# A change to a kernel

A Trainium2 kernel in raw Bass. Each change is traced through the code before it is run; then its result is given, and at the end why.

## The inputs

From the reference program:

~~~python
kernel_name = 'mk_adaln_attn_ffn_d2_seqx_r8_8de148'
~~~

The reference program's inputs, by name, type and shape:

~~~text
x: float32 [16, 128, 128]
cond_1024: float32 [16, 128]
L0_attn_key: float32 [256, 2, 128]
L0_attn_value: float32 [256, 2, 128]
L0_attn_in_proj_weight: float32 [384, 128]
L0_attn_out_weight: float32 [128, 128]
L0_cond2_weight_matrix: float32 [256, 128]
L0_cond2_W_proj: float32 [128, 128]
L0_cond2_b_proj: float32 [128]
L0_ffn_W_fc: float32 [512, 128]
L0_ffn_b_fc: float32 [512]
L0_ffn_A_fc: float32 [16, 128]
L0_ffn_B_fc: float32 [512, 16]
L0_ffn_W_proj: float32 [128, 512]
L0_ffn_b_proj: float32 [128]
L0_ffn_A_proj: float32 [16, 512]
L0_ffn_B_proj: float32 [128, 16]
L1_cond_Wx: float32 [128, 128]
L1_cond_Wh: float32 [128, 128]
L1_cond_b: float32 [128]
L1_attn_w_a: float32 [128, 128]
L1_attn_w_x: float32 [128, 128]
L1_attn_w_out: float32 [128, 64]
L1_attn_mat_v_real: float32 [64, 64]
L1_attn_mat_v_imag: float32 [64, 64]
L1_attn_last_hidden_real: float32 [64]
L1_attn_last_hidden_imag: float32 [64]
L1_cond2_Wxz: float32 [128, 128]
L1_cond2_bxz: float32 [128]
L1_cond2_Whz: float32 [128, 128]
L1_cond2_bhz: float32 [128]
L1_cond2_Wxr: float32 [128, 128]
L1_cond2_bxr: float32 [128]
L1_cond2_Whr: float32 [128, 128]
L1_cond2_bhr: float32 [128]
L1_cond2_Wxh: float32 [128, 128]
L1_cond2_bxh: float32 [128]
L1_cond2_Whh: float32 [128, 128]
L1_cond2_bhh: float32 [128]
L1_cond2_Whq: float32 [128, 128]
L1_cond2_bhq: float32 [128]
L1_ffn_Win: float32 [128, 64]
L1_ffn_bin_: float32 [64]
L1_ffn_W1: float32 [64, 16]
L1_ffn_b1: float32 [64, 16]
L1_ffn_W2: float32 [64, 16]
L1_ffn_b2: float32 [64]
L1_ffn_Wout: float32 [64, 128]
L1_ffn_bout: float32 [128]
~~~

## The kernel

This version passes the check below. Parts that the changes do not touch are left out, as marked.

~~~python
from contextlib import ExitStack
import numpy as np
import concourse.bass as bass
import concourse.mybir as mybir
F32 = mybir.dt.float32
F16 = mybir.dt.float16
BF16 = mybir.dt.bfloat16
I32 = mybir.dt.int32
ACT = mybir.ActivationFunctionType
ALU = mybir.AluOpType
AX = mybir.AxisListType
B, T, D = 16, 128, 128
TOK = B * T
NH, HD = 16, 8
F = 512
FB = F // 128
R = 16
NI = 64
NK = 8
CT = 8
CH = CT * B
NCH = T // CT
TILE = 512
NT = TOK // TILE
HB = B // 2
NEWTON_PER_CHUNK = 3
RSQRT_MAGIC = float(0x5f3759df)
RSQRT_STEPS = 3
QMAX = 127.0
ROUND = 12582912.0
def bc(ap, axis, n):
    v = ap.unsqueeze(axis)
    return v.to_broadcast(list(v.shape[:axis]) + [n] + list(v.shape[axis + 1:]))
def build(nc, d, out):
    with ExitStack() as ctx:
        def sb(name, shape, dt=F32):
            return ctx.enter_context(nc.sbuf_tensor(name, shape, dt))
        def sem(name):
            return ctx.enter_context(nc.semaphore(name))
        psum = ctx.enter_context(nc.psum_tensor("psum", [128, 8, 512], F32))
        bank = [psum[:, i, :] for i in range(8)]
        x_all = sb("x_all", [128, TOK])
        cond = sb("cond", [128, B])
        w_qkv = sb("w_qkv", [128, 3, 128])
        w_o = sb("w_o", [128, 128])
        ident = sb("ident", [128, 128])
        ones = sb("ones", [128, 128])
        kmask = sb("kmask", [128, 8])
        vmask = sb("vmask", [128, 8])
        rep_f = sb("rep_f", [128, CT, 128])
        rep = sb("rep", [128, CT, 128], BF16)
        c2_w = sb("c2_w", [128, 3, 128])
        c2_b = sb("c2_b", [128, 1])
        w_ff = sb("w_ff", [128, 2, F])
        a_ff = sb("a_ff", [R, 128 + F])
        b_ff = sb("b_ff", [R, F + 128])
        bias_ff = sb("bias_ff", [128, FB + 1])
# ... lines 58 to 62 left out
        a_t = sb("a_t", [128, 128])
        a_n = sb("a_n", [128, 128])
# ... lines 65 to 73 left out
        w2 = sb("w2", [128, NK])
        b2 = sb("b2", [64, 1])
        w_y = sb("w_y", [128, 128])
# ... lines 77 to 92 stand in the diff
        psumr = sb("psumr", [128, NH])
        prec = sb("prec", [128, NH])
        pt_par = sb("pt_par", [128, 2, 2, CH])
        attn = sb("attn", [128, NH, HD])
        attn_t = sb("attn_t", [128, CH])
        xx = sb("xx", [128, 2, 128])
        dd = sb("dd", [128, 128])
        two_i = sb("two_i", [128, 128])
        fro = sb("fro", [128, 4])
        wabs = sb("wabs", [128, 2, F])
        wq = sb("wq", [128, 2, F])
        wq2 = sb("wq2", [128, 2, F])
        wmax = sb("wmax", [128, 2])
        wrow = sb("wrow", [2, 128])
        wtop = sb("wtop", [2, 1])
        wdiag = sb("wdiag", [2, 2])
        wscale = sb("wscale", [128, 2])
        wrem = sb("wrem", [128, 3, 2])
        winv = sb("winv", [128, 2])
        w_eff = sb("w_eff", [128, 2, F])
        u_c2 = sb("u_c2", [128, B])
        u_pr = sb("u_pr", [128, B])
# ... lines 115 to 121 left out
        c_hi = sb("c_hi", [128, B], F16)
        c_lo = sb("c_lo", [128, B], F16)
# ... lines 124 to 156 left out
        hg = sb("hg", [128, 2, CT, B])
        hg_hi = sb("hg_hi", [128, B], F16)
        hg_lo = sb("hg_lo", [128, B], F16)
        y_g = sb("y_g", [128, 2 * CH])
        s_ff = sb("s_ff", [128, 2 * CH])
# ... lines 162 to 172 stand in the diff
             "s_psub", "s_exp", "s_psum", "s_prec", "s_pt", "s_ptb", "s_pv", "s_att", "s_attt", "s_attc", "s_o",
             "s_res"))
        (n_t, n_d, n_x, n_ev) = (sem(n) for n in ("n_t", "n_d", "n_x", "n_ev"))
        (f_lg, f_lgc, f_fc, f_ge, f_pr, f_x) = (sem(n) for n in ("f_lg", "f_lgc", "f_fc", "f_ge", "f_pr", "f_x"))
        (split_w, split_b, split_c, r_mm, r_h16, r_h, r_low) = (
            sem(n) for n in ("split_w", "split_b", "split_c", "r_mm", "r_h16", "r_h", "r_low"))
        (a_mm, a_cp, a_sq, a_mag, a_y, a_yy, a_myy, a_den, a_inv, a_root, a_fac, a_a4, a_xc, a_roll, a_xn, u_mm, u_cp, s_init, s_m, s_red, s_s,
         y_mm, x_1, v_inv, v_out) = (sem(n) for n in (
             "a_mm", "a_cp", "a_sq", "a_mag", "a_y", "a_yy", "a_myy", "a_den", "a_inv", "a_root", "a_fac", "a_a4", "a_xc", "a_roll", "a_xn",
             "u_mm", "u_cp", "s_init", "s_m", "s_red", "s_s", "y_mm", "x_1", "v_inv", "v_out"))
        (g_rmm, g_zmm, g_cmm, g_rs, g_zs, g_oz, g_hs, g_rh16, g_rh, g_rlo, g_zhs, g_ps, g_h16, g_h, g_hlo) = (
            sem(n) for n in ("g_rmm", "g_zmm", "g_cmm", "g_rs", "g_zs", "g_oz", "g_hs", "g_rh16", "g_rh", "g_rlo",
                             "g_zhs", "g_ps", "g_h16", "g_h", "g_hlo"))
        (y_pe, y_cp, i_mm, i_cp, q_re, q_mm, q_x, w2_set, o_mm, g_mm, g_cp, stored) = (sem(n) for n in (
            "y_pe", "y_cp", "i_mm", "i_cp", "q_re", "q_mm", "q_x", "w2_set", "o_mm", "g_mm", "g_cp", "stored"))
# ... lines 188 to 202 stand in the diff
                             (w_out2[:, :], "w_out2"), (v_ri[:, :, :], "v_ri"), (h0_ri[:, :], "h0_ri"),
                             (w_gx[:, :, :], "w_gx"), (b_in4[:, :, :], "b_in4"), (w_q[:, :], "w_q"),
                             (b_q[:, :], "b_q"), (w_in[:, :], "w_in"), (b_in[:, :], "b_in"), (w1[:, :], "w1"),
                             (b1[:, :], "b1"), (w2[:, :], "w2"), (b2[:, :], "b2"), (w_y[:, :], "w_y"),
                             (b_y[:, :], "b_y")):
                sp.dma_start(dst, d[src]).then_inc(ld_l1, 16)
            with sp.Fori(0, NCH // 2) as p:
                sp.wait_ge(q_x, p + 1)
# ... lines 211 to 217 stand in the diff
            pool.memset(q_par[:, :, :, :], 0.0).then_inc(zeros_set, 1)
            pool.memset(pt_par[:, :, :, :], 0.0).then_inc(zeros_set, 1)
            pool.memset(vinv_r[:, :], 0.0).then_inc(zeros_set, 1)
            pool.memset(g_out[:, :, :, :], 0.0).then_inc(zeros_set, 1)
            pool.memset(vinv_i[:, :], 0.0).then_inc(zeros_set, 1)
            pool.memset(s_end[:, :, :], 0.0).then_inc(zeros_set, 1)
            pool.wait_ge(ld_att, ATT_LOADS)
            pool.tensor_copy(rep[:, :, :], rep_f[:, :, :]).then_inc(rep_set, 1)
            pool.wait_ge(ld_rec, 16)
# ... lines 227 to 232 stand in the diff
                if i:
                    pool.wait_ge(w2_set, 1)
                pool.tensor_tensor(w2_d[half, :, :], bc(ident[half, half], 1, NK), bc(w2[half, :], 2, 64),
                                   ALU.mult).then_inc(w2_set, 1)
# ... lines 237 to 240 left out
            pool.tensor_tensor(b_r1[:, :, :], b_in4[:, :, :], b_s[:, 0, :, :], ALU.subtract).then_inc(split_b, 1)
# ... lines 242 to 244 left out
            pool.tensor_tensor(b_s[:, 2, :, :], b_r1[:, :, :], b_s[:, 1, :, :], ALU.subtract).then_inc(split_b, 1)
        ZEROS = 7
        FFN_AT = ({0: (1,), 1: (2,), 2: (3, 4), 3: (5, 6), 4: (7,)}, {5: (0,)})
        RELU_AT = ({0: (5,), 1: (6,), 3: (7,)}, {4: (0,), 5: (1, 2), 6: (3, 4)})
        def gate(w, par):
# ... lines 250 to 281 stand in the diff
            def newton_x(n):
# ... lines 283 to 351 stand in the diff
                    pe.wait_ge(f_lgc, t - 1)
                pe.matmul(bank[t % 2][:, :], c2_w[:, 2, :], x_all[:, TILE * t:TILE * t + TILE],
                          start=True, stop=True).then_inc(f_lg, 1)
                pe.wait_ge(f_lgc, t + 1)
                for k in range(FB):
                    if t >= 1:
                        pe.wait_ge(f_ge, FB * (t - 1) + k + 1)
                    pe.matmul(bank[2 + k][:, :], w_eff[:, 0, 128 * k:128 * k + 128], logits[:, t % 2, :],
# ... lines 360 to 362 left out
                for k in range(FB):
                    pe.wait_ge(f_ge, FB * t + k + 1)
                    mm = pe.matmul(bank[6][:, :], w_eff[:, 1, 128 * k:128 * k + 128], g_ff[:, t % 2, k, :],
                                   start=(k == 0), stop=(k == FB - 1))
# ... lines 367 to 369 left out
            for k in range(2):
                mm = pe.matmul(bank[7][:, 128 * k:128 * k + 128], v_ri[:, k, :], w_out2[0:64, :],
# ... lines 372 to 378 left out
            def bias(ps, w, first):
# ... lines 380 to 422 left out
            def tick(k, par, rnn, front, scan, gru, y_, ffn, pair):
                c1, c2, c3, c4 = k - 1, k - 2, k - 3, k - 4
                odd = 1 - par
                for j in range(CT):
# ... lines 427 to 494 left out
                    if front and j == 7:
                        pe.wait_ge(a_xn, c1 + 1)
                        pe.matmul(bank[4][:, 256:384], vinv_i[:, :], xc[:, odd, 0:2, 0:CT, :],
                                  start=False, stop=True).then_inc(u_mm, 1)
                    if j == 7 and rnn is True and not (isinstance(k, int) and k == NCH - 1):
                        pe.wait_ge(r_h16, CT * k + CT)
                        rnn_in(k + 1, odd)
            pe.wait_ge(v_inv, 4)
            rnn_in(0, 0)
# ... lines 504 to 540 stand in the diff
                    if t >= 2 and k == 0:
                        act.wait_ge(f_pr, t - 1)
                    act.activation(g_ff[:, t % 2, k, :], bank[2 + k][:, :], ACT.Gelu,
                                   bias=bias_ff[:, k:k + 1]).then_inc(f_ge, 1)
            act.wait_ge(ld_l1, L1_LOADS)
# ... lines 546 to 549 left out
            def tick(k, par, rnn, front, scan, gru, y_, ffn, pair):
                c1, c2, c3, c4 = k - 1, k - 2, k - 3, k - 4
                odd = 1 - par
                for j in range(CT):
                    cols = slice(B * j, B * j + B)
                    if gru:
# ... lines 556 to 560 left out
                        act.activation(g_omz[:, :], gate(1, odd)[:, cols], ACT.Sigmoid,
                                       scale=-1.0).then_inc(g_oz, 1)
# ... lines 563 to 568 left out
                    if ffn and par == 0 and j == 5:
                        act.wait_ge(g_mm, pair + 1)
                        act.activation(g_s[:, :], bank[7][0:64, 0:2 * CH], ACT.Identity,
                                       bias=b2[:, 0:1]).then_inc(g_cp, 1)
                    if front and j in (4, 5, 6):
                        square_step(c1, j - 4)
                    if front and j == 7:
# ... lines 576 to 582 left out
                        act.activation(xc[:, odd, 0, 1:CT + 1, :], xc[:, odd, 2, 1:CT + 1, :], ACT.Copy,
                                       scale=-1.0).then_inc(a_xn, 1)
# ... lines 585 to 592 left out
                    if y_ and j == 2:
                        act.wait_ge(y_pe, c4 + 1)
                        act.activation(y_g[:, CH * par:CH * par + CH], bank[6][:, CH * par:CH * par + CH],
                                       ACT.Identity, bias=b_q[:, 0:1]).then_inc(y_cp, 1)
                    if front and j == 7:
                        act.wait_ge(u_mm, c1 + 1)
                        u = bank[4][:, 256:384].rearrange("p (c n) -> p n c", c=2)
                        act.activation(u_first[:, :, :], u[:, 0:HB, :], ACT.Copy)
                        act.activation(m3[:, 0:NI - HB, :, 2], u[:, HB:NI, :], ACT.Copy).then_inc(u_cp, 1)
                    if ffn and par == 1 and j == 4:
                        act.wait_ge(i_mm, pair + 1)
                        act.activation(s_ff[:, :], bank[7][:, 256:512], ACT.Identity,
                                       bias=b_in[:, 0:1]).then_inc(i_cp, 1)
                        act.wait_ge(i_cp, pair + 1)
                    if ffn:
                        for kk in RELU_AT[par].get(j, ()):
                            act.activation(relu[:, kk, :], s_ff[:, :], ACT.Relu, bias=b1[:, kk:kk + 1],
                                           scale=w1[:, kk:kk + 1]).then_inc(q_re, 1)
# ... lines 611 to 657 stand in the diff
            dve.scalar_tensor_tensor(wrem[:, 1, :], wrem[:, 0, :], -QMAX - 1, top, ALU.mult, ALU.add).then_inc(s_div, 1)
            dve.wait_ge(s_div, 2)
# ... lines 660 to 695 stand in the diff
                                         ALU.mult, ALU.add).then_inc(n_d, 1)
# ... lines 697 to 758 stand in the diff
                    dve.wait_ge(f_fc, FB * (t - 1))
                dve.tensor_tensor(by_b(logits[:, t % 2, :]), by_b(bank[t % 2][:, :]), bc(u_pr[:, :], 1, TILE // B),
                                  ALU.add).then_inc(f_lgc, 1)
                dve.wait_ge(f_pr, t + 1)
                xt = x_all[:, TILE * t:TILE * t + TILE]
                dve.scalar_tensor_tensor(xt, bank[6][:, :], bias_ff[:, FB:FB + 1], xt,
                                         ALU.add, ALU.add).then_inc(f_x, 1)
            dve.wait_ge(zeros_set, ZEROS)
            dve.wait_ge(n_ev, NEWTON_PER_CHUNK * NCH)
            dve.tensor_copy(vinv_r[0:64, 0:64], xx[0:64, 1, 0:64]).then_inc(v_inv, 1)
            dve.tensor_copy(vinv_r[64:128, 64:128], xx[64:128, 1, 64:128]).then_inc(v_inv, 1)
            dve.tensor_copy(vinv_i[0:64, 0:64], xx[0:64, 1, 64:128]).then_inc(v_inv, 1)
            dve.tensor_scalar(vinv_i[64:128, 64:128], xx[64:128, 1, 0:64], -1.0, None, ALU.mult).then_inc(v_inv, 1)
            dve.wait_ge(ld_l1, L1_LOADS)
# ... lines 773 to 835 left out
            def tick(k, par, rnn, front, scan, gru, y_, ffn, pair):
                c1, c2, c3, c4 = k - 1, k - 2, k - 3, k - 4
                odd = 1 - par
                for j in range(CT):
# ... lines 840 to 883 left out
                    if scan and j == 5:
                        dve.wait_ge(y_mm, c2 + 1)
                        x1 = x_all[:, bass.ds(c2 * CH, CH)]
                        dve.tensor_tensor(x1, bank[6][:, 0:CH], x1, ALU.add).then_inc(x_1, 1)
                    if front and j in (4, 5, 6):
                        rsqrt_y(c1, j - 4)
                    if front and j == 4:
                        a_inverse(c1)
                    if front and j == 6:
                        scan_inputs(c1, odd)
                    if front and j == 7:
                        a_quads(c1)
                    if ffn and par == 0 and j == 6:
                        dve.wait_ge(q_mm, pair + 1)
                        at = bass.ds(pair * 2 * CH, 2 * CH)
# ... lines 899 to 904 stand in the diff
             5 <= k <= NCH + 4, (k - 5) // 2)
    for k in range(5):
        one(k)
    with eng.Fori(0, NCH // 2 - 3) as i:
        tick(2 * i + 5, 1, True, True, True, True, True, True, i)
        tick(2 * i + 6, 0, True, True, True, True, True, True, i)
    for k in range(NCH - 1, NCH + 5):
        one(k)
# ... lines 913 to 969 left out
~~~

## The check

Each version is built for the chip and then run in the instruction-level simulator with its race detector on. The run must end, and the outputs must be finite and agree with the reference within bounds. A version can fail by a data race, a semaphore race, a deadlock, NaN or inf, wrong values, a read of memory that it has not written, or a refusal by the build. The simulator fills memory that was never written with NaN and refuses most reads of bytes that still belong to an earlier tile.

## Change 1, to the kernel above

~~~diff
--- before.py
+++ after.py
@@ -77,16 +77,16 @@
         b_y = sb("b_y", [128, 1])
         prod = sb("prod", [128, NT, TILE])
         wts = sb("wts", [128, TOK])
-        smax = sb("smax", [128, TILE // B])
-        ssum = sb("ssum", [128, TILE // B])
-        srec = sb("srec", [128, TILE // B])
+        smax = sb("smax", [128, NT, TILE // B])
+        ssum = sb("ssum", [128, NT, TILE // B])
+        srec = sb("srec", [128, NT, TILE // B])
         qin = sb("qin", [128, 2, CH])
         q_par = sb("q_par", [128, 2, 2, CH])
         kbd = sb("kbd", [128, 2, CT, 8, 16])
         v_s = sb("v_s", [128, 2, 3, 128], BF16)
         v_r1 = sb("v_r1", [128, 128])
         v_r2 = sb("v_r2", [128, 128])
-        vbd = sb("vbd", [128, CT * 2, 8, 8])
+        vbd = sb("vbd", [128, 2, CT * 2, 8, 8])
         pmax = sb("pmax", [128, NH])
         pshift = sb("pshift", [128, NH, 16])
         probs = sb("probs", [128, NH, 16])
@@ -162,11 +162,15 @@
         relu = sb("relu", [128, NK, 2 * CH])
         w2_d = sb("w2_d", [128, NK, 64])
         g_s = sb("g_s", [64, 2 * CH])
-        ld_x, ld_att, ld_ff, ld_v, ld_rec, ld_l1 = (sem(n) for n in ("ld_x", "ld_att", "ld_ff", "ld_v", "ld_rec", "ld_l1"))
+        ld_w, ld_u, ld_x, ld_att, ld_ff, ld_v, ld_rec, ld_l1 = (
+            sem(n) for n in ("ld_w", "ld_u", "ld_x", "ld_att", "ld_ff", "ld_v", "ld_rec", "ld_l1"))
         zeros_set, rep_set, q_setup, h0_set, s_div = (sem(n) for n in ("zeros_set", "rep_set", "q_setup", "h0_set", "s_div"))
         (c_prod, c_sum, c_max, c_sub, c_exp, c_tot, c_rec, c_wts) = (
             sem(n) for n in ("c_prod", "c_sum", "c_max", "c_sub", "c_exp", "c_tot", "c_rec", "c_wts"))
-        (w_dve, w_pe, w_act) = (sem(n) for n in ("setup_dve", "setup_pe", "setup_act"))
+        (w_abs, w_max, w_row, w_top, w_diag, w_spread, w_scale, w_quot, w_err, w_lora, w_effs) = (sem(n) for n in (
+            "w_abs", "w_max", "w_row", "w_top", "w_diag", "w_spread", "w_scale", "w_quot", "w_err", "w_lora", "w_effs"))
+        (u_1, u_g, u_2, u_w, n_sq, n_fro, n_neg, n_sum, n_rec, n_x0) = (sem(n) for n in (
+            "u_1", "u_g", "u_2", "u_w", "n_sq", "n_fro", "n_neg", "n_sum", "n_rec", "n_x0"))
         (s_qin, s_qkv, s_qpar, s_kbd, s_v1, s_v2, s_vs, s_vrep, s_vbd, s_sc, s_pmax, s_psub, s_exp, s_psum, s_prec,
          s_pt, s_ptb, s_pv, s_att, s_attt, s_attc, s_o, s_res) = (sem(n) for n in (
              "s_qin", "s_qkv", "s_qpar", "s_kbd", "s_v1", "s_v2", "s_vs", "s_vrep", "s_vbd", "s_sc", "s_pmax",
@@ -188,15 +192,15 @@
         block = ctx.enter_context(nc.Block())
         @block.sync
         def _(sp):
-            sp.dma_start(x_all[:, :], d["x"]).then_inc(ld_x, 16)
-            sp.dma_start(cond[:, :], d["cond"]).then_inc(ld_x, 16)
-            for dst, src in ((w_qkv[:, :, :], "w_qkv"), (w_o[:, :], "w_o"), (ident[:, :], "ident"),
+            sp.dma_start(w_ff[:, :, :], d["w_ff"]).then_inc(ld_w, 16)
+            sp.dma_start(ident[:, :], d["ident"]).then_inc(ld_w, 16)
+            for t in range(NT):
+                at = slice(TILE * t, TILE * t + TILE)
+                sp.dma_start(x_all[:, at], d["x"][:, at]).then_inc(ld_x, 16)
+            for dst, src in ((w_qkv[:, :, :], "w_qkv"), (w_o[:, :], "w_o"),
                              (kmask[:, :], "kmask"), (vmask[:, :], "vmask"), (rep_f[:, :, :], "rep")):
                 sp.dma_start(dst, d[src]).then_inc(ld_att, 16)
-            for dst, src in ((a_t[:, :], "a_t"), (a_n[:, :], "a_n")):
-                sp.dma_start(dst, d[src]).then_inc(ld_v, 16)
-            for dst, src in ((w_ff[:, :, :], "w_ff"), (a_ff[:, :], "a_ff"), (b_ff[:, :], "b_ff"),
-                             (bias_ff[:, :], "bias_ff"), (c2_w[:, :, :], "c2_w"), (c2_b[:, :], "c2_b")):
+            for dst, src in ((a_ff[:, :], "a_ff"), (b_ff[:, :], "b_ff"), (bias_ff[:, :], "bias_ff")):
                 sp.dma_start(dst, d[src]).then_inc(ld_ff, 16)
             sp.dma_start(w_rec[:, :, :], d["w_rec"]).then_inc(ld_rec, 16)
             for dst, src in ((w_rnn[:, :], "w_rnn"), (w_ax[:, :, :], "w_ax"),
@@ -211,7 +215,7 @@
                 sp.dma_start(out[:, bass.ds(p * 2 * CH, 2 * CH)],
                              x_all[:, bass.ds(p * 2 * CH, 2 * CH)]).then_inc(stored, 16)
             sp.wait_ge(stored, 16 * (NCH // 2))
-        ATT_LOADS, FF_LOADS, V_LOADS, L1_LOADS = 16 * 6, 16 * 6, 16 * 2, 16 * 17
+        W_LOADS, U_LOADS, ATT_LOADS, FF_LOADS, V_LOADS, L1_LOADS = 16 * 2, 16 * 3, 16 * 5, 16 * 3, 16 * 2, 16 * 17
         @block.gpsimd
         def _(pool):
             pool.memset(ones[:, :], 1.0).then_inc(zeros_set, 1)
@@ -227,6 +231,7 @@
             pool.tensor_copy(w_hi[:, :, :], w_rec[:, :, :]).then_inc(split_w, 1)
             pool.wait_ge(split_w, 1)
             pool.tensor_tensor(w_lo[:, :, :], w_rec[:, :, :], w_hi[:, :, :], ALU.subtract).then_inc(split_w, 1)
+            pool.wait_ge(ld_w, W_LOADS)
             pool.wait_ge(ld_l1, L1_LOADS)
             pool.wait_ge(split_w, 2)
             for i, half in enumerate((slice(0, 64), slice(64, 128))):
@@ -250,32 +255,32 @@
             return bank[2 * par + w % 2][:, CH * (w // 2):CH * (w // 2) + CH]
         @block.tensor
         def _(pe):
-            pe.wait_ge(zeros_set, ZEROS)
-            pe.wait_ge(w_dve, 2)
-            pe.matmul(bank[7][:, 0:1], ones[:, :], fro[:, 0:1], start=True, stop=True).then_inc(w_pe, 1)
+            pe.wait_ge(zeros_set, 1)
+            pe.wait_ge(ld_w, W_LOADS)
+            pe.wait_ge(w_max, 1)
+            pe.matmul(bank[6][0:2, 0:128], wmax[:, :], ident[:, :], start=True, stop=True).then_inc(w_row, 1)
+            pe.wait_ge(w_diag, 1)
+            pe.matmul(bank[6][:, 128:130], ones[0:2, :], wdiag[:, :], start=True, stop=True).then_inc(w_spread, 1)
+            pe.wait_ge(ld_u, U_LOADS)
+            pe.matmul(bank[5][:, 0:B], c2_w[:, 0, :], cond[:, :], start=True, stop=True).then_inc(u_1, 1)
+            pe.wait_ge(u_g, 1)
+            pe.matmul(bank[5][:, B:2 * B], c2_w[:, 1, :], u_c2[:, :], start=True, stop=True).then_inc(u_2, 1)
+            pe.wait_ge(n_fro, 1)
+            pe.matmul(bank[7][:, 0:1], ones[:, :], fro[:, 0:1], start=True, stop=True).then_inc(n_sum, 1)
             for t in range(NT):
                 pe.wait_ge(c_prod, t + 1)
-                if t >= 2:
-                    pe.wait_ge(c_sub, t - 1)
-                pe.matmul(bank[t % 2][:, :], ones[:, :], prod[:, t, :], start=True, stop=True).then_inc(c_sum, 1)
-            pe.wait_ge(ld_att, ATT_LOADS)
-            pe.wait_ge(w_dve, 7)
-            pe.matmul(bank[6][0:2, 0:128], wmax[:, :], ident[:, :], start=True, stop=True).then_inc(w_pe, 1)
-            pe.wait_ge(w_dve, 9)
-            pe.matmul(bank[6][:, 128:130], ones[0:2, :], wdiag[:, :], start=True, stop=True).then_inc(w_pe, 1)
-            pe.wait_ge(ld_ff, FF_LOADS)
-            pe.matmul(bank[4][:, :], a_ff[:, 0:128], b_ff[:, 0:F], start=True, stop=True).then_inc(w_pe, 1)
-            for k in range(FB):
-                mm = pe.matmul(bank[5][:, 128 * k:128 * k + 128], a_ff[:, 128 + 128 * k:256 + 128 * k],
-                               b_ff[:, F:F + 128], start=True, stop=True)
-            mm.then_inc(w_pe, 1)
-            pe.matmul(bank[3][:, 0:B], c2_w[:, 0, :], cond[:, :], start=True, stop=True).then_inc(w_pe, 1)
-            pe.wait_ge(w_act, 1)
-            pe.matmul(bank[3][:, 16:16 + B], c2_w[:, 1, :], u_c2[:, :], start=True, stop=True).then_inc(w_pe, 1)
-            pe.wait_ge(w_dve, 17)
+                pe.matmul(bank[t][:, :], ones[:, :], prod[:, t, :], start=True, stop=True).then_inc(c_sum, 1)
+            def low_rank():
+                pe.wait_ge(ld_ff, FF_LOADS)
+                pe.wait_ge(c_sub, 2)
+                pe.matmul(bank[0][:, :], a_ff[:, 0:128], b_ff[:, 0:F], start=True, stop=True)
+                for k in range(FB):
+                    mm = pe.matmul(bank[1][:, 128 * k:128 * k + 128], a_ff[:, 128 + 128 * k:256 + 128 * k],
+                                   b_ff[:, F:F + 128], start=True, stop=True)
+                mm.then_inc(w_lora, 1)
             def newton_t(n):
                 if isinstance(n, int) and n == 0:
-                    pe.wait_ge(w_dve, 6)
+                    pe.wait_ge(n_x0, 1)
                 else:
                     pe.wait_ge(n_ev, n)
                 pe.matmul(bank[7][:, 0:128], a_t[:, :], xx[:, 0, :], start=True, stop=True).then_inc(n_t, 1)
@@ -283,69 +288,86 @@
                 pe.wait_ge(n_d, n + 1)
                 pe.matmul(bank[7][:, 128:256], xx[:, 1, :], dd[:, :], start=True, stop=True)
                 pe.matmul(bank[7][:, 256:384], dd[:, :], xx[:, 1, :], start=True, stop=True).then_inc(n_x, 1)
-            def qkv(c, par, first):
+            def qkv(c, par):
                 pe.wait_ge(s_qin, c + 1)
-                if not first:
+                if not (isinstance(c, int) and c == 0):
+                    pe.wait_ge(s_kbd, c)
                     pe.wait_ge(s_vs, c)
                 pe.matmul(bank[4][:, 0:128], w_qkv[:, 0, :], qin[:, par, :], start=True, stop=True)
                 pe.matmul(bank[4][:, 128:256], w_qkv[:, 1, :], qin[:, par, :], start=True, stop=True)
                 pe.matmul(bank[4][:, 256:384], qin[:, par, :], w_qkv[:, 2, :],
                           start=True, stop=True).then_inc(s_qkv, 1)
-            def attention(c, par, last):
-                n = NEWTON_PER_CHUNK * c
-                pe.wait_ge(s_vs, c + 1)
-                for g in range(4):
-                    for o in range(2):
-                        pos = 2 * g + o
+            def attention(c, par, front, back, ahead, ahead2):
+                n, odd, b = NEWTON_PER_CHUNK * c, 1 - par, c - 1
+                if front:
+                    pe.wait_ge(s_qpar, 2 * c + 2)
+                    pe.wait_ge(s_kbd, c + 1)
+                    if back:
+                        pe.wait_ge(s_psub, c)
+                        newton_x(n - 1)
+                    for g in range(4):
+                        for h in range(2):
+                            for o in range(2):
+                                mm = pe.matmul(psum[32 * g:32 * g + 32, 2 + h, 0:128],
+                                               q_par[64 * h:64 * h + 64, par, o, 32 * g:32 * g + 32],
+                                               kbd[64 * h:64 * h + 64, par, 2 * g + o, :, :],
+                                               start=(o == 0), stop=(o == 1))
+                    mm.then_inc(s_sc, 1)
+                if back:
+                    pe.wait_ge(s_exp, c)
+                    for h in range(2):
+                        mm = pe.transpose(bank[5][:, 128 * h:128 * h + 128], probs[:, 8 * h:8 * h + 8, :], ident[:, :])
+                    mm.then_inc(s_pt, 1)
+                    if not front:
+                        newton_x(n - 1)
+                if front:
+                    pe.wait_ge(s_vs, c + 1)
+                    if back:
+                        pe.wait_ge(s_vbd, 2 * c)
+                    for pos in range(CT):
                         for part in range(3):
                             mm = pe.matmul(bank[pos // 4][:, 128 * (pos % 4):128 * (pos % 4) + 128],
                                            rep[:, pos, :], v_s[:, par, part, :],
                                            start=(part == 0), stop=(part == 2))
-                mm.then_inc(s_vrep, 1)
-                pe.wait_ge(s_qpar, 2 * c + 2)
-                pe.wait_ge(s_kbd, c + 1)
-                newton_t(n)
-                for g in range(4):
-                    for h in range(2):
-                        for o in range(2):
-                            mm = pe.matmul(psum[32 * g:32 * g + 32, 2 + h, 0:128],
-                                           q_par[64 * h:64 * h + 64, par, o, 32 * g:32 * g + 32],
-                                           kbd[64 * h:64 * h + 64, par, 2 * g + o, :, :],
-                                           start=(o == 0), stop=(o == 1))
-                mm.then_inc(s_sc, 1)
-                newton_x(n)
-                if not last:
-                    qkv(c + 1, 1 - par, False)
-                newton_t(n + 1)
-                pe.wait_ge(s_exp, c + 1)
-                for h in range(2):
-                    mm = pe.transpose(bank[5][:, 128 * h:128 * h + 128], probs[:, 8 * h:8 * h + 8, :], ident[:, :])
-                mm.then_inc(s_pt, 1)
-                newton_x(n + 1)
-                pe.wait_ge(s_ptb, 2 * c + 2)
-                pe.wait_ge(s_vbd, 2 * c + 2)
-                for g in range(4):
-                    for h in range(2):
-                        for o in range(2):
-                            mm = pe.matmul(bank[6][32 * g:32 * g + 32, 64 * h:64 * h + 64],
-                                           pt_par[:, o, h, 32 * g:32 * g + 32], vbd[:, 2 * (2 * g + o) + h, :, :],
-                                           start=(o == 0), stop=(o == 1))
-                mm.then_inc(s_pv, 1)
-                newton_t(n + 2)
-                pe.wait_ge(s_att, c + 1)
-                pe.transpose(bank[6][:, 128:256], attn[:, :, :], ident[:, :]).then_inc(s_attt, 1)
-                newton_x(n + 2)
-                pe.wait_ge(s_attc, c + 1)
-                pe.matmul(bank[6][:, 256:384], w_o[:, :], attn_t[:, :], start=True, stop=True).then_inc(s_o, 1)
+                    mm.then_inc(s_vrep, 1)
+                    newton_t(n)
+                if ahead:
+                    qkv(c + 1, odd)
+                if back:
+                    pe.wait_ge(s_ptb, 2 * c)
+                    pe.wait_ge(s_vbd, 2 * c)
+                if front:
+                    newton_x(n)
+                if back:
+                    for g in range(4):
+                        for h in range(2):
+                            for o in range(2):
+                                mm = pe.matmul(bank[6][32 * g:32 * g + 32, 64 * h:64 * h + 64],
+                                               pt_par[:, o, h, 32 * g:32 * g + 32],
+                                               vbd[:, odd, 2 * (2 * g + o) + h, :, :],
+                                               start=(o == 0), stop=(o == 1))
+                    mm.then_inc(s_pv, 1)
+                if front:
+                    newton_t(n + 1)
+                if back:
+                    pe.wait_ge(s_att, c)
+                    pe.transpose(bank[6][:, 128:256], attn[:, :, :], ident[:, :]).then_inc(s_attt, 1)
+                if front:
+                    newton_x(n + 1)
+                if back:
+                    pe.wait_ge(s_attc, c)
+                    pe.matmul(bank[6][:, 256:384], w_o[:, :], attn_t[:, :], start=True, stop=True).then_inc(s_o, 1)
+                if front:
+                    newton_t(n + 2)
+            pe.wait_ge(ld_att, ATT_LOADS)
+            qkv(0, 0)
+            low_rank()
+            pe.wait_ge(zeros_set, ZEROS)
             pe.wait_ge(rep_set, 1)
-            qkv(0, 0, True)
-            attention(0, 0, False)
-            attention(1, 1, False)
-            with pe.Fori(1, NCH // 2 - 1) as i:
-                attention(2 * i, 0, False)
-                attention(2 * i + 1, 1, False)
-            attention(NCH - 2, 0, False)
-            attention(NCH - 1, 1, True)
+            pe.wait_ge(c_sub, NT)
+            pe.wait_ge(w_effs, 2)
+            pe.wait_ge(u_w, 1)
+            run_attention(pe, attention)
             pe.wait_ge(s_res, NCH)
             for t in range(NT):
                 if t >= 2:
@@ -504,37 +526,66 @@
             run_ticks(pe, tick)
         @block.scalar
         def _(act):
+            for dst, src in ((cond[:, :], "cond"), (c2_w[:, :, :], "c2_w"), (c2_b[:, :], "c2_b")):
+                act.dma_start(dst, d[src]).then_inc(ld_u, 16)
+            for dst, src in ((a_t[:, :], "a_t"), (a_n[:, :], "a_n")):
+                act.dma_start(dst, d[src]).then_inc(ld_v, 16)
+            act.wait_ge(ld_w, W_LOADS)
+            act.activation(wabs[:, :, :], w_ff[:, :, :], ACT.Abs).then_inc(w_abs, 1)
+            act.wait_ge(ld_u, U_LOADS)
+            act.wait_ge(u_1, 1)
+            act.activation(u_c2[:, :], bank[5][:, 0:B], ACT.Gelu, bias=c2_b[:, 0:1]).then_inc(u_g, 1)
             for t in range(NT):
                 act.wait_ge(c_sub, t + 1)
                 act.activation(wts[:, TILE * t:TILE * t + TILE], prod[:, t, :], ACT.Exp,
                                scale=float(D) ** -0.5).then_inc(c_exp, 1)
-            act.wait_ge(w_pe, 6)
-            act.activation(u_c2[:, :], bank[3][:, 0:B], ACT.Gelu, bias=c2_b[:, 0:1]).then_inc(w_act, 1)
             def newton_ev(n):
                 act.wait_ge(n_x, n + 1)
                 act.activation(xx[:, :, :], bank[7][:, 128:384], ACT.Copy).then_inc(n_ev, 1)
-            def attention(c, par, last):
-                n = NEWTON_PER_CHUNK * c
-                newton_ev(n)
-                act.wait_ge(s_psub, c + 1)
-                act.activation(probs[:, :, :], pshift[:, :, :], ACT.Exp, scale=HD ** -0.5).then_inc(s_exp, 1)
-                act.wait_ge(s_pt, c + 1)
+            def qkv_parts(c, par):
+                act.wait_ge(s_qkv, c + 1)
                 for o in range(2):
-                    src = bank[5][:, 0:256].rearrange("p (h g o s) -> p h g o s", h=2, g=4, o=2)[:, :, :, o, :]
-                    dst = pt_par[:, o, :, :].rearrange("p h (g o s) -> p h g o s", g=4, o=2)[:, :, :, o, :]
-                    act.activation(dst, src, ACT.Copy).then_inc(s_ptb, 1)
-                newton_ev(n + 1)
-                act.wait_ge(s_attt, c + 1)
-                act.activation(attn_t[:, :], bank[6][:, 128:256], ACT.Copy).then_inc(s_attc, 1)
-                newton_ev(n + 2)
+                    src = bank[4][:, 0:CH].rearrange("p (g o s) -> p g o s", g=4, o=2)[:, :, o, :]
+                    dst = q_par[:, par, o, :].rearrange("p (g o s) -> p g o s", g=4, o=2)[:, :, o, :]
+                    act.activation(dst, src, ACT.Copy).then_inc(s_qpar, 1)
+            def k_heads(c, par, heads):
+                for h in heads:
+                    op = act.activation(kbd[:, par, :, h, :], bank[4][:, 128:256].rearrange("p (o s) -> p o s", o=CT),
+                                        ACT.Copy, scale=kmask[:, h:h + 1])
+                    if h == 7:
+                        op.then_inc(s_kbd, 1)
+            def attention(c, par, front, back, ahead, ahead2):
+                n, odd = NEWTON_PER_CHUNK * c, 1 - par
+                if back:
+                    act.wait_ge(s_pt, c)
+                    for o in range(2):
+                        src = bank[5][:, 0:256].rearrange("p (h g o s) -> p h g o s", h=2, g=4, o=2)[:, :, :, o, :]
+                        dst = pt_par[:, o, :, :].rearrange("p h (g o s) -> p h g o s", g=4, o=2)[:, :, :, o, :]
+                        act.activation(dst, src, ACT.Copy).then_inc(s_ptb, 1)
+                    newton_ev(n - 1)
+                if front:
+                    act.wait_ge(s_psub, c + 1)
+                    if back:
+                        act.wait_ge(s_psum, c)
+                    act.activation(probs[:, :, :], pshift[:, :, :], ACT.Exp, scale=HD ** -0.5).then_inc(s_exp, 1)
+                if ahead:
+                    qkv_parts(c + 1, odd)
+                if front:
+                    newton_ev(n)
+                if ahead:
+                    k_heads(c + 1, odd, range(5))
+                if back:
+                    act.wait_ge(s_attt, c)
+                    act.activation(attn_t[:, :], bank[6][:, 128:256], ACT.Copy).then_inc(s_attc, 1)
+                if front:
+                    newton_ev(n + 1)
+                if ahead:
+                    k_heads(c + 1, odd, range(5, 8))
             act.wait_ge(zeros_set, ZEROS)
-            attention(0, 0, False)
-            attention(1, 1, False)
-            with act.Fori(1, NCH // 2 - 1) as i:
-                attention(2 * i, 0, False)
-                attention(2 * i + 1, 1, False)
-            attention(NCH - 2, 0, False)
-            attention(NCH - 1, 1, True)
+            act.wait_ge(ld_att, ATT_LOADS)
+            qkv_parts(0, 0)
+            k_heads(0, 0, range(8))
+            run_attention(act, attention)
             for t in range(NT):
                 for k in range(FB):
                     act.wait_ge(f_fc, FB * t + k + 1)
@@ -611,47 +662,14 @@
             run_ticks(act, tick)
         @block.vector
         def _(dve):
-            dve.wait_ge(ld_v, V_LOADS)
-            dve.tensor_tensor(dd[:, :], a_n[:, :], a_n[:, :], ALU.mult).then_inc(w_dve, 1)
-            dve.wait_ge(w_dve, 1)
-            dve.tensor_reduce(fro[:, 0:1], dd[:, :], AX.X, ALU.add).then_inc(w_dve, 1)
-            dve.tensor_scalar(a_n[0:64, 64:128], a_n[0:64, 64:128], -1.0, None, ALU.mult).then_inc(w_dve, 1)
-            dve.tensor_scalar(a_t[64:128, 0:64], a_t[64:128, 0:64], -1.0, None, ALU.mult).then_inc(w_dve, 1)
-            dve.wait_ge(ld_x, 32)
-            def by_b(ap):
-                return ap.rearrange("p (t b) -> p t b", b=B)
-            for t in range(NT):
-                dve.tensor_tensor(by_b(prod[:, t, :]), by_b(x_all[:, TILE * t:TILE * t + TILE]),
-                                  bc(cond[:, :], 1, TILE // B), ALU.mult).then_inc(c_prod, 1)
-            dve.wait_ge(w_pe, 1)
-            dve.reciprocal(fro[:, 1:2], bank[7][:, 0:1]).then_inc(w_dve, 1)
-            dve.wait_ge(w_dve, 5)
-            dve.tensor_scalar(xx[:, 0, :], a_t[:, :], fro[:, 1:2], 2.0, ALU.mult, ALU.mult)
-            dve.tensor_scalar(xx[:, 1, :], a_n[:, :], fro[:, 1:2], 2.0, ALU.mult, ALU.mult).then_inc(w_dve, 1)
-            for t in range(NT):
-                dve.wait_ge(c_sum, t + 1)
-                dve.tensor_reduce(smax[:, :], by_b(bank[t % 2][:, :]), AX.X, ALU.max).then_inc(c_max, 1)
-                dve.wait_ge(c_max, t + 1)
-                dve.tensor_tensor(by_b(prod[:, t, :]), by_b(bank[t % 2][:, :]), bc(smax[:, :], 2, B),
-                                  ALU.subtract).then_inc(c_sub, 1)
-                dve.wait_ge(c_exp, t + 1)
-                wt = wts[:, TILE * t:TILE * t + TILE]
-                dve.tensor_reduce(ssum[:, :], by_b(wt), AX.X, ALU.add).then_inc(c_tot, 1)
-                dve.wait_ge(c_tot, t + 1)
-                dve.reciprocal(srec[:, :], ssum[:, :]).then_inc(c_rec, 1)
-                dve.wait_ge(c_rec, t + 1)
-                dve.tensor_tensor(by_b(wt), by_b(wt), bc(srec[:, :], 2, B), ALU.mult).then_inc(c_wts, 1)
-            dve.wait_ge(ld_ff, FF_LOADS)
-            dve.wait_ge(zeros_set, ZEROS)
-            dve.scalar_tensor_tensor(wabs[:, :, :], w_ff[:, :, :], -1.0, w_ff[:, :, :],
-                                     ALU.mult, ALU.max).then_inc(q_setup, 1)
-            dve.wait_ge(q_setup, 1)
-            dve.tensor_reduce(wmax[:, :], wabs[:, :, :], AX.X, ALU.max).then_inc(w_dve, 1)
-            dve.wait_ge(w_pe, 2)
-            dve.tensor_reduce(wtop[:, :], bank[6][0:2, 0:128], AX.X, ALU.max).then_inc(w_dve, 1)
-            dve.wait_ge(w_dve, 8)
-            dve.tensor_scalar(wdiag[:, :], ident[0:2, 0:2], wtop[:, 0:1], None, ALU.mult).then_inc(w_dve, 1)
-            dve.wait_ge(w_pe, 3)
+            dve.wait_ge(w_abs, 1)
+            dve.wait_ge(ld_w, W_LOADS)
+            dve.tensor_reduce(wmax[:, :], wabs[:, :, :], AX.X, ALU.max).then_inc(w_max, 1)
+            dve.wait_ge(w_row, 1)
+            dve.tensor_reduce(wtop[:, :], bank[6][0:2, 0:128], AX.X, ALU.max).then_inc(w_top, 1)
+            dve.wait_ge(w_top, 1)
+            dve.tensor_scalar(wdiag[:, :], ident[0:2, 0:2], wtop[:, 0:1], None, ALU.mult).then_inc(w_diag, 1)
+            dve.wait_ge(w_spread, 1)
             top = bank[6][:, 128:130]
             dve.tensor_scalar(wrem[:, 0, :], top, 1.0 / QMAX, None, ALU.mult).then_inc(s_div, 1)
             dve.wait_ge(s_div, 1)
@@ -660,36 +678,46 @@
             dve.tensor_tensor(wrem[:, 2, :], wrem[:, 1, :], wrem[:, 0, :], ALU.add).then_inc(s_div, 1)
             dve.wait_ge(s_div, 3)
             dve.scalar_tensor_tensor(wscale[:, :], wrem[:, 2, :], 1.0 / QMAX, wrem[:, 0, :],
-                                     ALU.mult, ALU.add).then_inc(w_dve, 1)
-            dve.wait_ge(w_dve, 10)
+                                     ALU.mult, ALU.add).then_inc(w_scale, 1)
+            dve.wait_ge(w_scale, 1)
             dve.reciprocal(winv[:, :], wscale[:, :]).then_inc(s_div, 1)
             dve.wait_ge(s_div, 4)
             for k in range(2):
-                dve.tensor_scalar(wq[:, k, :], w_ff[:, k, :], winv[:, k:k + 1], None,
-                                  ALU.mult).then_inc(w_dve, 1)
-            dve.wait_ge(w_dve, 12)
+                dve.tensor_scalar(wq[:, k, :], w_ff[:, k, :], winv[:, k:k + 1], None, ALU.mult).then_inc(w_quot, 1)
+            dve.wait_ge(w_quot, 2)
             dve.tensor_scalar(wq2[:, :, :], wq[:, :, :], ROUND, ROUND, ALU.add, ALU.subtract).then_inc(q_setup, 1)
+            dve.wait_ge(q_setup, 1)
+            dve.tensor_scalar(wq[:, :, :], wq2[:, :, :], -QMAX - 1, QMAX, ALU.max, ALU.min).then_inc(q_setup, 1)
             dve.wait_ge(q_setup, 2)
-            dve.tensor_scalar(wq[:, :, :], wq2[:, :, :], -QMAX - 1, QMAX, ALU.max, ALU.min).then_inc(q_setup, 1)
-            dve.wait_ge(q_setup, 3)
             for k in range(2):
                 dve.scalar_tensor_tensor(wq2[:, k, :], wq[:, k, :], wscale[:, k:k + 1], w_ff[:, k, :],
-                                         ALU.mult, ALU.subtract).then_inc(w_dve, 1)
-            dve.wait_ge(w_dve, 14)
-            dve.tensor_tensor(wq[:, :, :], w_ff[:, :, :], wq2[:, :, :], ALU.add).then_inc(q_setup, 1)
-            dve.wait_ge(q_setup, 4)
-            dve.wait_ge(w_pe, 5)
-            for k in range(2):
-                dve.scalar_tensor_tensor(w_eff[:, k, :], bank[4 + k][:, :], 2.0, wq[:, k, :],
-                                         ALU.mult, ALU.add).then_inc(w_dve, 1)
-            dve.wait_ge(w_pe, 7)
-            dve.tensor_copy(u_pr[:, :], bank[3][:, 16:16 + B]).then_inc(w_dve, 1)
-            dve.tensor_copy(c_hi[:, :], cond[:, :]).then_inc(split_c, 1)
-            dve.wait_ge(split_c, 1)
-            dve.tensor_tensor(c_lo[:, :], cond[:, :], c_hi[:, :], ALU.subtract).then_inc(split_c, 1)
-            dve.tensor_scalar(two_i[:, :], ident[:, :], 2.0, None, ALU.mult).then_inc(q_setup, 1)
-            dve.wait_ge(q_setup, 5)
-            dve.wait_ge(c_wts, NT)
+                                         ALU.mult, ALU.subtract).then_inc(w_err, 1)
+            dve.wait_ge(ld_v, V_LOADS)
+            dve.tensor_tensor(dd[:, :], a_n[:, :], a_n[:, :], ALU.mult).then_inc(n_sq, 1)
+            dve.wait_ge(n_sq, 1)
+            dve.tensor_reduce(fro[:, 0:1], dd[:, :], AX.X, ALU.add).then_inc(n_fro, 1)
+            dve.tensor_scalar(a_n[0:64, 64:128], a_n[0:64, 64:128], -1.0, None, ALU.mult).then_inc(n_neg, 1)
+            dve.tensor_scalar(a_t[64:128, 0:64], a_t[64:128, 0:64], -1.0, None, ALU.mult).then_inc(n_neg, 1)
+            def by_b(ap):
+                return ap.rearrange("p (t b) -> p t b", b=B)
+            def cond_prod(t):
+                dve.wait_ge(ld_x, 16 * (t + 1))
+                dve.tensor_tensor(by_b(prod[:, t, :]), by_b(x_all[:, TILE * t:TILE * t + TILE]),
+                                  bc(cond[:, :], 1, TILE // B), ALU.mult).then_inc(c_prod, 1)
+            def cond_shift(t):
+                dve.wait_ge(c_sum, t + 1)
+                dve.tensor_reduce(smax[:, t, :], by_b(bank[t][:, :]), AX.X, ALU.max).then_inc(c_max, 1)
+                dve.wait_ge(c_max, t + 1)
+                dve.tensor_tensor(by_b(prod[:, t, :]), by_b(bank[t][:, :]), bc(smax[:, t, :], 2, B),
+                                  ALU.subtract).then_inc(c_sub, 1)
+            def cond_norm(t):
+                dve.wait_ge(c_exp, t + 1)
+                wt = by_b(wts[:, TILE * t:TILE * t + TILE])
+                dve.tensor_reduce(ssum[:, t, :], wt, AX.X, ALU.add).then_inc(c_tot, 1)
+                dve.wait_ge(c_tot, t + 1)
+                dve.reciprocal(srec[:, t, :], ssum[:, t, :]).then_inc(c_rec, 1)
+                dve.wait_ge(c_rec, t + 1)
+                dve.tensor_tensor(wt, wt, bc(srec[:, t, :], 2, B), ALU.mult).then_inc(c_wts, 1)
             def newton_d(n):
                 dve.wait_ge(n_t, n + 1)
                 dve.scalar_tensor_tensor(dd[:, :], bank[7][:, 0:128], -1.0, two_i[:, :],
@@ -697,62 +725,102 @@
             def q_in(c, par):
                 dve.tensor_tensor(qin[:, par, :], x_all[:, bass.ds(c * CH, CH)], wts[:, bass.ds(c * CH, CH)],
                                   ALU.mult).then_inc(s_qin, 1)
-            def kv(c, par):
+            def v_parts(c, par):
+                v = bank[4][:, 256:384]
                 dve.wait_ge(s_qkv, c + 1)
-                for o in range(2):
-                    src = bank[4][:, 0:CH].rearrange("p (g o s) -> p g o s", g=4, o=2)[:, :, o, :]
-                    dst = q_par[:, par, o, :].rearrange("p (g o s) -> p g o s", g=4, o=2)[:, :, o, :]
-                    dve.tensor_copy(dst, src).then_inc(s_qpar, 1)
-                v = bank[4][:, 256:384]
+                dve.wait_ge(s_kbd, c + 1)
                 dve.tensor_copy(v_s[:, par, 0, :], v).then_inc(s_v1, 1)
                 dve.wait_ge(s_v1, 2 * c + 1)
                 dve.tensor_tensor(v_r1[:, :], v, v_s[:, par, 0, :], ALU.subtract).then_inc(s_v1, 1)
-                dve.tensor_tensor(kbd[:, par, :, :, :], bc(bank[4][:, 128:256].rearrange("p (o s) -> p o s", o=CT), 2, 8),
-                                  bc(bc(kmask[:, :], 1, CT), 3, 16), ALU.mult).then_inc(s_kbd, 1)
                 dve.wait_ge(s_v1, 2 * c + 2)
                 dve.tensor_copy(v_s[:, par, 1, :], v_r1[:, :]).then_inc(s_v2, 1)
                 dve.wait_ge(s_v2, c + 1)
                 dve.tensor_tensor(v_s[:, par, 2, :], v_r1[:, :], v_s[:, par, 1, :], ALU.subtract).then_inc(s_vs, 1)
-            def attention(c, par, last):
-                n = NEWTON_PER_CHUNK * c
-                if not last:
-                    q_in(c + 1, 1 - par)
-                dve.wait_ge(s_vrep, c + 1)
-                for k in range(2):
-                    dve.tensor_tensor(vbd[:, 8 * k:8 * k + 8, :, :],
-                                      bank[k][:, :].rearrange("p (o h e) -> p o h e", o=8, h=8),
-                                      bc(bc(vmask[:, :], 1, 8), 3, 8), ALU.mult).then_inc(s_vbd, 1)
-                newton_d(n)
-                dve.wait_ge(s_sc, c + 1)
-                sc = psum[:, 2:4, 0:128].rearrange("p k (h t) -> p k h t", h=8)
-                dve.tensor_reduce(pmax[:, :].rearrange("p (k h) -> p k h", k=2), sc, AX.X, ALU.max).then_inc(s_pmax, 1)
-                dve.wait_ge(s_pmax, c + 1)
-                dve.tensor_tensor(pshift[:, :, :].rearrange("p (k h) t -> p k h t", k=2), sc,
-                                  bc(pmax[:, :].rearrange("p (k h) -> p k h", k=2), 3, 16), ALU.subtract).then_inc(s_psub, 1)
-                if not last:
-                    kv(c + 1, 1 - par)
-                newton_d(n + 1)
-                dve.wait_ge(s_exp, c + 1)
-                dve.tensor_reduce(psumr[:, :], probs[:, :, :], AX.X, ALU.add).then_inc(s_psum, 1)
-                dve.wait_ge(s_psum, c + 1)
-                dve.reciprocal(prec[:, :], psumr[:, :]).then_inc(s_prec, 1)
-                dve.wait_ge(s_prec, c + 1)
-                dve.wait_ge(s_pv, c + 1)
-                dve.tensor_tensor(attn[:, :, :], bank[6][:, 0:128].rearrange("p (h e) -> p h e", h=NH),
-                                  bc(prec[:, :], 2, HD), ALU.mult).then_inc(s_att, 1)
-                newton_d(n + 2)
-                dve.wait_ge(s_o, c + 1)
-                xc_ = x_all[:, bass.ds(c * CH, CH)]
-                dve.tensor_tensor(xc_, bank[6][:, 256:384], xc_, ALU.add).then_inc(s_res, 1)
+            def attention(c, par, front, back, ahead, ahead2):
+                n, odd = NEWTON_PER_CHUNK * c, 1 - par
+                if back:
+                    dve.wait_ge(s_exp, c)
+                    dve.tensor_reduce(psumr[:, :], probs[:, :, :], AX.X, ALU.add).then_inc(s_psum, 1)
+                if front:
+                    dve.wait_ge(s_sc, c + 1)
+                    sc = psum[:, 2:4, 0:128].rearrange("p k (h t) -> p k h t", h=8)
+                    dve.tensor_reduce(pmax[:, :].rearrange("p (k h) -> p k h", k=2), sc, AX.X, ALU.max).then_inc(s_pmax, 1)
+                if back:
+                    dve.wait_ge(s_psum, c)
+                    dve.reciprocal(prec[:, :], psumr[:, :]).then_inc(s_prec, 1)
+                if front:
+                    dve.wait_ge(s_pmax, c + 1)
+                    dve.tensor_tensor(pshift[:, :, :].rearrange("p (k h) t -> p k h t", k=2), sc,
+                                      bc(pmax[:, :].rearrange("p (k h) -> p k h", k=2), 3, 16),
+                                      ALU.subtract).then_inc(s_psub, 1)
+                    newton_d(n)
+                    dve.wait_ge(s_vrep, c + 1)
+                    for k in range(2):
+                        if k and back:
+                            dve.wait_ge(s_prec, c)
+                            dve.wait_ge(s_pv, c)
+                            dve.tensor_tensor(attn[:, :, :], bank[6][:, 0:128].rearrange("p (h e) -> p h e", h=NH),
+                                              bc(prec[:, :], 2, HD), ALU.mult).then_inc(s_att, 1)
+                        dve.tensor_tensor(vbd[:, par, 8 * k:8 * k + 8, :, :],
+                                          bank[k][:, :].rearrange("p (o h e) -> p o h e", o=8, h=8),
+                                          bc(bc(vmask[:, :], 1, 8), 3, 8), ALU.mult).then_inc(s_vbd, 1)
+                elif back:
+                    dve.wait_ge(s_prec, c)
+                    dve.wait_ge(s_pv, c)
+                    dve.tensor_tensor(attn[:, :, :], bank[6][:, 0:128].rearrange("p (h e) -> p h e", h=NH),
+                                      bc(prec[:, :], 2, HD), ALU.mult).then_inc(s_att, 1)
+                if front:
+                    newton_d(n + 1)
+                if ahead2:
+                    q_in(c + 2, par)
+                if back:
+                    dve.wait_ge(s_o, c)
+                    xc_ = x_all[:, bass.ds((c - 1) * CH, CH)]
+                    dve.tensor_tensor(xc_, bank[6][:, 256:384], xc_, ALU.add).then_inc(s_res, 1)
+                if front:
+                    newton_d(n + 2)
+                if ahead:
+                    v_parts(c + 1, odd)
+            dve.wait_ge(ld_u, U_LOADS)
+            cond_prod(0)
+            dve.wait_ge(n_sum, 1)
+            dve.reciprocal(fro[:, 1:2], bank[7][:, 0:1]).then_inc(n_rec, 1)
+            cond_prod(1)
+            cond_shift(0)
+            cond_prod(2)
+            cond_shift(1)
+            dve.wait_ge(n_rec, 1)
+            dve.wait_ge(n_neg, 2)
+            dve.tensor_scalar(xx[:, 0, :], a_t[:, :], fro[:, 1:2], 2.0, ALU.mult, ALU.mult)
+            dve.tensor_scalar(xx[:, 1, :], a_n[:, :], fro[:, 1:2], 2.0, ALU.mult, ALU.mult).then_inc(n_x0, 1)
+            cond_norm(0)
+            dve.wait_ge(c_wts, 1)
             q_in(0, 0)
-            kv(0, 0)
-            attention(0, 0, False)
-            attention(1, 1, False)
-            with dve.Fori(1, NCH // 2 - 1) as i:
-                attention(2 * i, 0, False)
-                attention(2 * i + 1, 1, False)
-            attention(NCH - 2, 0, False)
-            attention(NCH - 1, 1, True)
+            cond_prod(3)
+            q_in(1, 1)
+            cond_shift(2)
+            cond_norm(1)
+            cond_shift(3)
+            cond_norm(2)
+            cond_norm(3)
+            dve.wait_ge(ld_att, ATT_LOADS)
+            dve.wait_ge(zeros_set, ZEROS)
+            v_parts(0, 0)
+            dve.wait_ge(w_err, 2)
+            dve.tensor_tensor(wq[:, :, :], w_ff[:, :, :], wq2[:, :, :], ALU.add).then_inc(q_setup, 1)
+            dve.tensor_scalar(two_i[:, :], ident[:, :], 2.0, None, ALU.mult).then_inc(q_setup, 1)
+            dve.wait_ge(u_2, 1)
+            dve.tensor_copy(u_pr[:, :], bank[5][:, B:2 * B]).then_inc(u_w, 1)
+            dve.tensor_copy(c_hi[:, :], cond[:, :]).then_inc(split_c, 1)
+            dve.wait_ge(split_c, 1)
+            dve.tensor_tensor(c_lo[:, :], cond[:, :], c_hi[:, :], ALU.subtract).then_inc(split_c, 1)
+            dve.wait_ge(q_setup, 4)
+            dve.wait_ge(w_lora, 1)
+            for k in range(2):
+                dve.scalar_tensor_tensor(w_eff[:, k, :], bank[k][:, :], 2.0, wq[:, k, :],
+                                         ALU.mult, ALU.add).then_inc(w_effs, 1)
+            dve.wait_ge(c_wts, NT)
+            run_attention(dve, attention)
             for t in range(NT):
                 dve.wait_ge(f_lg, t + 1)
                 if t >= 2:
@@ -899,6 +967,15 @@
                         dve.scalar_tensor_tensor(x_all[:, at], bank[7][:, 256:512], b_y[:, 0:1], x_all[:, at],
                                                  ALU.add, ALU.add).then_inc(q_x, 1)
             run_ticks(dve, tick)
+def run_attention(eng, attention):
+    def one(c):
+        attention(c, c % 2, c < NCH, c >= 1, c + 1 < NCH, c + 2 < NCH)
+    one(0)
+    with eng.Fori(0, NCH // 2 - 2) as i:
+        attention(2 * i + 1, 1, True, True, True, True)
+        attention(2 * i + 2, 0, True, True, True, True)
+    for c in range(NCH - 3, NCH + 1):
+        one(c)
 def run_ticks(eng, tick):
     def one(k):
         tick(k, k % 2, k < NCH, 1 <= k <= NCH, 2 <= k <= NCH + 1, 3 <= k <= NCH + 2, 4 <= k <= NCH + 3,
~~~

### Trace

1. Hunks in the diff's order.
   - Buffers: `smax`, `ssum`, `srec` gain an NT axis; `vbd` gains a parity axis.
   - Semaphores: `w_dve`, `w_pe`, `w_act` are replaced by named ones; `ld_w`, `ld_u` are added.
   - Loads: `w_ff` and `ident` go on `ld_w`; x becomes four DMAs on `ld_x`; `cond`, `c2_w`, `c2_b`, `a_t`, `a_n` are issued from `act`. Load constants are renumbered.
   - Pool: one added wait on `ld_w`.
   - PE: set-up is reordered over banks 0–7; `low_rank` uses banks 0 and 1; `attention` is pipelined by one chunk.
   - ACT: `Abs`, `qkv_parts` and `k_heads` are added.
   - DVE: set-up is split into `cond_prod`, `cond_shift`, `cond_norm`; `v_parts` replaces `kv`.
   - `run_attention` is new.

2. Load counts. `ld_w` has 2 DMAs against 32, `ld_u` 3 against 48, `ld_att` 5 against 80, `ld_ff` 3 against 48, `ld_v` 2 against 32. Every wait on these is for the full total, so it can pass only when all the group's DMAs have landed.

3. `ld_x` is different. The queue runs `for t in range(NT)` with `sp.dma_start(x_all[:, at], d["x"][:, at]).then_inc(ld_x, 16)`, NT = 2048/512 = 4, and no wait between the issues. All four can be in flight, and together they bring `ld_x` to 64. The reader does `dve.wait_ge(ld_x, 16 * (t + 1))`: 16, 32, 48, 64.

4. Can the wait for 16 be met by something other than DMA 0? Each [128, 512] DMA spans 128 partitions and runs on 16 engines, each posting +1 as its share lands. Fifteen increments of DMA 0 and one of DMA 1 make 16 as well. The Trainium skill's page on DMA states exactly this for two DMAs in flight on one semaphore: the wait can pass before the earlier one has fully landed, and completion is not FIFO per issuing engine. Then `cond_prod(0)` reads `x_all[:, 0:512]` with a share missing.

5. Could another wait close it? Before `cond_prod(0)`, DVE waits on `w_abs`, `ld_w`, `ld_v`, `ld_u` and PE results; none follows from the x DMAs. The waits for 32 and 48 have the same defect, and only 64 is a total. The old code waited `ld_x` for 32, the total of its two loads, so the exposure is new. This place stays open.

6. Set-up on PE and DVE. PE goes `w_max`, `w_row`, `w_diag`, `w_spread`, `u_1`, `u_g`, `u_2`, `n_fro`, `n_sum`, then the four `c_prod`. DVE supplies `w_max`, `w_diag` and later `n_fro` before it needs `n_sum`; ACT supplies `w_abs` and `u_g` without a `c_*` wait. No cycle. `zeros_set` at 1 means `ones`, because that memset is the first of Pool's increments.

7. Counts of reused semaphores. `q_setup` now gets 1 (round), 2 (clip), 3 (`wq` add), 4 (`two_i`); waits are 1, 2 and 4. `s_div` still runs 1 to 4. `dve.wait_ge(w_err, 2)` orders the `wq` overwrite after both reads of it.

8. Set-up banks. `cond_shift(t)` reads bank t, one per tile. `low_rank` writes banks 0 and 1 after `pe.wait_ge(c_sub, 2)`, when both are drained. `vrep` later writes banks 0 and 1 after `w_effs` 2, and scores use banks 2 and 3 after `c_sub` 4. Bank 5 is freed by `u_w`. Bank 7's sum is read before `n_x0`, on which `newton_t(0)` waits.

9. Bank 4. For chunk c+1 `qkv` waits `s_kbd` c+1 and `s_vs` c+1, so ACT's and DVE's reads of chunk c have ended. DVE reads v only after `dve.wait_ge(s_kbd, c + 1)`, so ACT and DVE do not meet in the bank.

10. Trips of `attention`. c = 0 has no back part; Fori i = 0..5 covers c = 1..12; then 13, 14, 15, 16, the last with no front part. Newton: `newton_x(n - 1)` carries each chunk's third step over; at c = 16 it is step 47, and ACT's `newton_ev(n - 1)` matches. That gives 48 in all, the count `v_inv` needs.

11. Middle trip c = 5. PE waits `s_psub` 5, `n_d` 15, then posts `s_sc` 6; `s_exp` 5 gives `s_pt` 5; `s_vbd` 10 frees banks 0 and 1. DVE has done all these in the previous trip. ACT after `s_pt` posts `s_ptb` 10 and `n_ev` 15, which `newton_t(15)` needs. PE's `qkv(6)` needs `s_qin` 7, from `q_in(c + 2)` of trip 4. DVE's `s_pv` 5 follows PE's `newton_x(15)`, whose `n_d` 16 DVE posted before it. No wait is circular.

12. Is bank 6 overwritten under the residual read? PV at trip c follows `newton_x(n)`, which needs `newton_d(n)`, behind the prior trip's residual on DVE's FIFO queue. At c = 16, `newton_x(47)` needs `newton_d(47)`, which follows the residual of trip 15. Closed by `pe.wait_ge(n_d, n + 1)`.

13. Slot reuse. `vbd[par]` at c was last read by PV of chunk c−2, awaited by `s_pv` c−1 one trip earlier. `probs` waits `s_pt` c and `s_psum` c. `pshift` follows `s_exp` c. `qin[par]` for c+2 follows `s_qkv` c+1, which `v_parts(c)` awaited. `q_par` and `kbd` of the odd slot follow `s_psub`, hence `s_sc`. All ordered.

14. Operands. `k_heads` uses Copy with a [128, 1] `kmask` scale from SBUF, reads PSUM and writes SBUF; the Trainium skill lists scale as an immediate or a per-partition pointer. `vbd` grows by 4096 bytes and the three statistics by 1152; the total cannot be formed from the printed lines.

15. Forecast. The pipeline's slots and counts hold. The fault met first is `dve.wait_ge(ld_x, 16 * (t + 1))`: partial counts on a semaphore with four unordered DMAs. This is a wait that different increments can meet, and it does not depend on values. The stale read of `x_all` is its consequence, so a semaphore race is the likeliest report; a pass remains possible only if same-queue DMAs are treated as ordered.

Verdict before the run: it fails with a semaphore race (chance of passing: 25 in 100).

### Result

The version failed with a semaphore race.

~~~text
SemaphoreRace: DVE (I-4016) waits for semaphore $102 ld_x >= 16, which can be met by SP (I-54) (incremented it to 16) and also by SP (I-57) (incremented it to 64): on hardware the wait may pass after either.
~~~

## Trying a fix

Step 4 found this fault. DVE I-4016 is the wait of `cond_prod(0)` for `ld_x` at 16; SP I-54 and I-57 are the first and fourth x loads, reaching 16 and 64. Each in-flight tile needs its own semaphore; waiting for 64 would lose per-tile loading.

~~~diff
--- before.py
+++ after.py
@@ -163,6 +163,7 @@
         w2_d = sb("w2_d", [128, NK, 64])
         g_s = sb("g_s", [64, 2 * CH])
-        ld_w, ld_u, ld_x, ld_att, ld_ff, ld_v, ld_rec, ld_l1 = (
-            sem(n) for n in ("ld_w", "ld_u", "ld_x", "ld_att", "ld_ff", "ld_v", "ld_rec", "ld_l1"))
+        ld_w, ld_u, ld_att, ld_ff, ld_v, ld_rec, ld_l1 = (
+            sem(n) for n in ("ld_w", "ld_u", "ld_att", "ld_ff", "ld_v", "ld_rec", "ld_l1"))
+        ld_x = [sem("ld_x%d" % t) for t in range(NT)]
         zeros_set, rep_set, q_setup, h0_set, s_div = (sem(n) for n in ("zeros_set", "rep_set", "q_setup", "h0_set", "s_div"))
         (c_prod, c_sum, c_max, c_sub, c_exp, c_tot, c_rec, c_wts) = (
@@ -197,5 +198,5 @@
             for t in range(NT):
                 at = slice(TILE * t, TILE * t + TILE)
-                sp.dma_start(x_all[:, at], d["x"][:, at]).then_inc(ld_x, 16)
+                sp.dma_start(x_all[:, at], d["x"][:, at]).then_inc(ld_x[t], 16)
             for dst, src in ((w_qkv[:, :, :], "w_qkv"), (w_o[:, :], "w_o"),
                              (kmask[:, :], "kmask"), (vmask[:, :], "vmask"), (rep_f[:, :, :], "rep")):
@@ -702,5 +703,5 @@
                 return ap.rearrange("p (t b) -> p t b", b=B)
             def cond_prod(t):
-                dve.wait_ge(ld_x, 16 * (t + 1))
+                dve.wait_ge(ld_x[t], 16)
                 dve.tensor_tensor(by_b(prod[:, t, :]), by_b(x_all[:, TILE * t:TILE * t + TILE]),
                                   bc(cond[:, :], 1, TILE // B), ALU.mult).then_inc(c_prod, 1)
~~~

Each `ld_x[t]` receives 16 from one load only, so the wait for 16 means that tile t has landed whole, and all four waits are made. Three more semaphores are allocated: the printed names after $102 reach about $236, under 256 if the left-out lines hold few. The other printed load waits are group totals. A data race in the pipelined attention, hidden by this early report, is the main remaining risk. Chance of passing: 80 in 100.

The patched version passed the check.

The pass confirms that the reported race came from the shared `ld_x` and that three added semaphores fit, which the forecast's guess at left-out lines had left open; the patched version was not run on a chip. The patch cures the fault: each wait for 16 is now the whole count of one load. It gives up no overlap and no part of the change, only three semaphores. The printed lines show no other place to mend.

## Why change 1 failed

The deciding rule is in the Trainium skill's DMA page: two DMAs in flight on one semaphore can fill each other's count, so each in-flight slot needs its own. Before the change, the x load was a single DMA that shared the semaphore with `cond`, and DVE waited for the full total of both. A chip would be exposed as well: that page reports stale partitions observed on trn2 from such a wait; this kernel's stale read on a chip is not run.

The trace in hindsight. Steps 3 to 5 decided it. One detail of step 11 is wrong: it credits DVE with all the counts that it lists, but `s_exp` 5 is posted by ACT, also in the previous trip, so its conclusion stands. The pass of the patched version, which differs only in `ld_x`, settles for the simulator the doubts closed in steps 6 to 13 about set-up order, bank reuse and the pipelined `attention`. The space total in step 14 rested on left-out lines; the build of both versions settles it. Step 15's reservation about same-queue ordering is settled by the message, which lets either of two DMAs from the SP queue meet the wait. No second fault showed.

To carry over. When several DMAs share a semaphore, as when one load is split, check whether any wait asks for less than the total of all DMAs that can be in flight on it at that wait. Where there is no wait between the issues, such a partial count does not show that any one DMA has landed whole, even on one queue.
